# A change to a kernel

A Trainium2 kernel in raw Bass. Each change is traced through the code before it is run; then its result is given, and at the end why.

## The inputs

From the reference program:

~~~python
kernel_name = 'mk_gnn_preln_d4_gnn_r16_73e607'
~~~

The reference program's inputs, by name, type and shape:

~~~text
x: float32 [625, 512]
src: int32 [10625]
dst: int32 [10625]
edge_attr_64: float32 [10625, 64]
edge_type_2: int32 [10625]
L0_gnn_basis1: float32 [30, 512, 512]
L0_gnn_att1: float32 [2, 30]
L0_gnn_gate_w1: float32 [2, 512, 1]
L0_gnn_root1: float32 [512, 512]
L0_gnn_bias1: float32 [512]
L0_gnn_basis2: float32 [30, 512, 512]
L0_gnn_att2: float32 [2, 30]
L0_gnn_gate_w2: float32 [2, 512, 1]
L0_gnn_root2: float32 [512, 512]
L0_gnn_bias2: float32 [512]
L1_gnn_W_gcn: float32 [512, 512]
L1_gnn_b_gcn: float32 [512]
L1_gnn_W_dense: float32 [512, 512]
L1_gnn_b_dense: float32 [512]
L2_gnn_W1: float32 [1088, 512]
L2_gnn_b1: float32 [512]
L2_gnn_W2: float32 [512, 512]
L2_gnn_b2: float32 [512]
L2_gnn_W3: float32 [1024, 512]
L2_gnn_b3: float32 [512]
L2_gnn_W4: float32 [512, 512]
L2_gnn_b4: float32 [512]
L2_gnn_gamma: float32 [512]
L2_gnn_beta: float32 [512]
L3_gnn_W: float32 [512, 1024]
L3_gnn_b: float32 [512]
~~~

## The kernel

This version passes the check below. Parts that the changes do not touch are left out, as marked.

~~~python
import itertools
from contextlib import ExitStack
import numpy as np
import concourse.bass as bass
from concourse import mybir
F32 = mybir.dt.float32
F32R = mybir.dt.float32r
BF16 = mybir.dt.bfloat16
FP16 = mybir.dt.float16
I32 = mybir.dt.int32
ALU = mybir.AluOpType
ACT = mybir.ActivationFunctionType
AX_X = mybir.AxisListType.X
P = 128
N = 625
E = 10625
D = 512
ED = 64
NB = 30
NT = -(-N // P)
NP = NT * P
KT = D // P
# ... lines 23 to 40 left out
def gnn_stack(nc, a, out):
    ctx = ExitStack()
    with ctx:
# ... lines 44 to 47 left out
        def sem(name):
            if name not in sems:
                sems[name] = nc.alloc_semaphore(name)
            return sems[name]
# ... lines 52 to 64 left out
        PS = ctx.enter_context(nc.psum_tensor("PS", [P, 8, 512], F32))
# ... lines 66 to 86 left out
        gate_z, gate_e = small[:, 5, :], small[:, 6, :]
# ... lines 88 to 126 left out
        def rows_pe(pe, tag, terms, banks):
            for c in range(NT):
                if above_zero(c + 1 - len(banks)):
                    pe.wait_ge(sem(tag + "_ev"), c + 1 - len(banks))
                for n, (l, r) in enumerate(terms):
# ... lines 132 to 139 left out
        with early:
# ... lines 141 to 143 left out
            counts = [counts_rec[:, NT * NP * r:NT * NP * (r + 1)].rearrange("p (c n) -> p c n", c=NT) for r in range(2)]
            w_rel = [sb(f"w_rel{l}", [P, 2, KT, D], F32, early) for l in range(2)]
            ring1 = sb("ring1", [P, RING1, 4 * D], F32, early)
            ring2 = sb("ring2", [P, RING2, LOW * D], F32, early)
            y_more = sb("y_more", [P, 2, D], F32, early)
            stage = sb("stage", [P, STAGE, D], F32, early)
            root = sb("root", [P, KT, D], F32, early)
            rows_in = sb("rows_in", [P, 4, D], F32, early)
            packed = sb("packed", [P, NT, NP], F32, early)
            ones_part = sb("ones_part", [P, NP], F32, early)
            is_slot = sb("is_slot", [P, HOT, P], FP16, early)
            is_src = sb("is_src", [P, HOT, NP], FP16, early)
            words = sb("words", [1, SC // 8], I32, early)
            node_of_col = sb("node_of_col", [P, NP], FP16, early)
            idx = sb("idx", [P, ET, 2], I32, early)
            ends = sb("ends", [P, 2, ET], F32, early)
            kind = sb("kind", [P, ET], F32, early)
            att_col = [sb(f"att_col{l}", [QROWS, 2], F32, early) for l in range(2)]
            quarter = sb("quarter", [QROWS, 4], F32, early)
            mixer = [sb(f"mixer{l}", [QROWS, 32], F32, early) for l in range(2)]
            att2 = sb("att2", [P, 2 * NB], F32, early)
            gate_cols = sb("gate_cols", [P, KT, 4], F32, early)
            bgcn_col = sb("bgcn_col", [P, KT], F32, early)
            rec3_src = sb("rec3_src", [P, SUB, REC], F32, early)
            place = sb("place", [P, 2, ET], F32, early)
            etype = slot_row[:, 0, :]
            bgcn_rep = stage[:, 0, :].rearrange("p (k n) -> p k n", k=KT)
            shift_row = ones_part[:, 0:D]
            earlier = sb("earlier", [P, P], BF16, early)
            earlier_tile = sb("earlier_tile", [P, ET + 1], BF16, early)
            one_col = sb("one_col", [P, 1], BF16, early)
            sort_space = w_rel[1][:].rearrange("p r k o -> p (r k o)")
            sort_at = list(itertools.accumulate([0, NG * P, NG * ET, NG * (ET + 1), 2 * ET, 2 * ET, 2 * ET, 2 * SC, 2 * NG, 2 * NG, 2 * NG, NG, 2 * ET, 4 * SC, SC // 8, D // 2]))
            part = lambda j: sort_space[:, sort_at[j]:sort_at[j + 1]]
            per_tile = part(0).bitcast(BF16).rearrange("p (d k q) -> p d k q", d=2, k=NG)
            ranks = part(1).rearrange("p (k t) -> p k t", k=NG)
            in_group = part(2).bitcast(BF16).rearrange("p (d k t) -> p d k t", d=2, k=NG)
            group, slot, slot_tile = (part(j).rearrange("p (d t) -> p d t", d=2) for j in (3, 4, 5))
            chunk_f = part(6).rearrange("p (d t) -> p d t", d=2)
            tiles_of, first_tile, first_slot = (part(j).rearrange("p (d k) -> p d k", d=2) for j in (7, 8, 9))
            group_id = part(10)
            values = part(11).rearrange("p (j t) -> p j t", j=2)
            by_chunk = part(12).rearrange("p (j t) -> p j t", j=4)
            words_f, none = part(13), part(14).bitcast(BF16)
            blank = ring2[:].rearrange("p b o -> p (b o)")[:, 0:SC // 2 * REC]
            adj = ring1[:, 0:2, :].rearrange("p b o -> p (b o)")[:, 0:NT * NP].rearrange("p (c n) -> p c n", c=NT)
            w_gcnT, w_dense = (ring2[:, 4 * j:4 * j + 4, :] for j in range(2))
            all_edges = packed
            w_both = packed[:].rearrange("p c n -> p (c n)")[:, 0:KT * D].rearrange("p (k o) -> p k o", k=KT)
            w_ij = [w_rel[0][:, r, :, :] for r in range(2)]
# ... lines 194 to 199 stand in the diff
            TAIL_OF = lambda c: (5, c * TAIL) if c < 4 else (6, 0)
            SORT_RING, SORT_W = HOT * NP // (P + 2 * SC), P + 2 * SC
            hots = is_src[:].rearrange("p b n -> p (b n)")[:, 0:SORT_RING * SORT_W].rearrange("p (b n) -> p b n", b=SORT_RING)
            tails = PS[:, 5:7, :].rearrange("p b (u o) -> p (b u) o", o=TAIL)
            NCOLS = COLS1 + COLS2
            MIX_FIRST, MIX_SORT, MIX_COUNT = 2, range(2, 80, 4), tuple(t - (t == 57) for t in (1 + 33 * k // 10 for k in range(26)))
            SORT_MIXED = MIX_FIRST + len(MIX_SORT)
# ... lines 207 to 216 stand in the diff
            piece = lambda n: ("mix1", n) if n < COLS1 else ("mix2", n - COLS1)
            SUM2_BEFORE_H1 = (16, 11, 11, 11, 11)
            assert late_at[-1] == NCOLS and COLS1 < W1_BEFORE and sum(SUM2_BEFORE_H1) <= 2 * NB
            side = {}
            block = early.enter_context(nc.Block())
            @block.tensor
            def _(pe):
                def solo(name):
                    if side:
                        pe.wait_ge(sem("side_ev"), len(side))
                    side[name] = len(side)
                    return SIDE
                def turn(name, alone):
                    n = len(side)
                    pe.wait_ge(sem("side_ev"), max(n - 2, alone))
                    side[name] = n
                    return 5 + n % 3
                def sort(e):
                    pe.wait_ge(sem("one_hot"), 3 * e + 3)
                    nc.tensor.matmul(PS[:, MOVE_BANK, 0:2 * SC], hots[:, e % SORT_RING, 0:P], hots[:, e % SORT_RING, P:SORT_W],
                                     start=(e == 0), stop=(e == ET - 1), skip_group_check=True).then_inc(sem("hot_used"), 1)
                def clear(g):
                    if g:
                        pe.wait_ge(sem("packing"), NT * g)
                        pe.wait_ge(sem("packed"), NT * g)
                    else:
                        pe.wait_ge(sem("zeros"), 1)
                        pe.wait_ge(sem("rank_read"), 2)
                        pe.wait_ge(sem("by_chunk"), 4)
                    for bank in range(7):
                        nc.tensor.matmul(PS[:, bank, 0:512 if bank < 6 else TAIL], none[:, 0:P], none[:, 0:512 if bank < 6 else TAIL],
                                         start=True, stop=False, skip_group_check=True)
                def count(t, c):
                    pe.wait_ge(sem("one_hot"), 3 * ET + 2 * t + 2)
                    nc.tensor.matmul(PS[:, bass.ds(c, 1), :].rearrange("p c o -> p (c o)"), is_slot[:, t % HOT, :], is_src[:, t % HOT, 0:512],
                                     start=False, stop=False, skip_group_check=True)
                    nc.tensor.matmul(tails[:, bass.ds(c, 1), :].rearrange("p c o -> p (c o)"), is_slot[:, t % HOT, :], is_src[:, t % HOT, 512:NP],
                                     start=False, stop=False, skip_group_check=True).then_inc(sem("hot_used"), 1)
                def tile_sums():
                    pe.wait_ge(sem("in_group"), 3)
                    pe.wait_ge(sem("one_col"), 1)
                    for d in range(2):
                        for k in range(NG):
                            m = nc.tensor.matmul(PS[0:ET, SORT_BANK, d * NG + k:d * NG + k + 1], in_group[:, d, k, 0:ET], one_col[:],
                                                 start=(d == 0 and k == 0), stop=True, skip_group_check=True)
                    m.then_inc(sem("tile_sums"), 1)
                def rank(d):
                    for k in range(NG):
                        nc.tensor.matmul(PS[:, SORT_BANK, k * (ET + 1):(k + 1) * (ET + 1)], per_tile[0:ET, d, k, :], earlier_tile[0:ET, :],
                                         start=(k == 0), stop=False, skip_group_check=True)
                    nc.tensor.matmul(PS[:, SORT_BANK, 0:NG * (ET + 1)], earlier[:], in_group[:, d, :, :].rearrange("p k t -> p (k t)"),
                                     start=False, stop=True, skip_group_check=True).then_inc(sem("ranked"), 1)
                def mix(n, bank):
                    pe.wait_ge(sem(f"basis_in{slot_of[n]}"), 16 * times[n] + 16)
                    for c in range(4):
                        m = nc.tensor.matmul(PS[32 * c:32 * c + 32, bank, :], mixer[n // COLS1][:], ring1[0:QROWS, slot_of[n], c * D:(c + 1) * D],
                                             start=True, stop=True)
                    m.then_inc(sem("side_mm"), 1)
                def turn_rows(c, bank):
                    for k in range(KT):
                        m = nc.tensor.transpose(PS[:, bank, k * P:(k + 1) * P], h_rows[:, c, k * P:(k + 1) * P], ident[:])
                    m.then_inc(sem("side_mm"), 1)
                def gates(l, chunks, bank):
                    for n, c in enumerate(chunks):
                        for k in range(KT):
                            m = nc.tensor.matmul(PS[:, bank, 2 * n:2 * n + 2], hT[:, k, c * P:(c + 1) * P], gate_cols[:, k, 2 * l:2 * l + 2],
                                                 start=(n == 0 and k == 0), stop=True, skip_group_check=True)
                    m.then_inc(sem("side_mm"), 1)
                def product(c, w, bank):
                    for k in range(KT):
                        m = nc.tensor.matmul(PS[:, bank, :], hT[:, k, c * P:(c + 1) * P], w[:, k, :], start=(k == 0), stop=(k == KT - 1))
                    return m
                def root_rows(c):
                    for k in range(KT):
                        m = nc.tensor.matmul(PS[:, c, :], hT[:, k, c * P:(c + 1) * P], root[:, k, :], start=(k == 0), stop=False)
                    return m
                def gathered(c, l):
                    for m_ in range(NT):
# ... lines 295 to 301 stand in the diff
                mix(0, solo(piece(0)))
                tile_sums()
                mix(1, solo(piece(1)))
                pe.wait_ge(sem("per_tile"), 1)
                pe.wait_ge(sem("tri_in"), 32)
                rank(1)
                pe.wait_ge(sem("rank_read"), 1)
                rank(0)
                for e in range(ET):
                    sort(e)
                    if e in MIX_SORT:
                        n = MIX_FIRST + MIX_SORT.index(e)
                        mix(n, solo(piece(n)))
                    if e in T0_AT:
                        c = T0_AT.index(e)
                        pe.wait_ge(sem("ident_in"), 16)
                        pe.wait_ge(sem("norm_rows"), c + 1)
                        turn_rows(c, solo(("T0", c)))
                    if e == G0_AT:
                        pe.wait_ge(sem("gate_in"), 16)
                        gates(0, range(NT), solo("G0"))
                    if e in R0_SORT:
                        c = R0_SORT.index(e)
                        pe.wait_ge(sem("root_in"), 16)
                        product(c, root, solo(("R0", c))).then_inc(sem("side_mm"), 1)
                pe.wait_ge(sem("words"), 1)
                for t in range(NS):
                    if t % PART == 0:
                        clear(t // PART)
                    if t % 8 == 0:
                        word = pe.value_load(words[0:1, t // 8:t // 8 + 1], min_val=0, max_val=8**8 - 1)
                    count(t, (word >> 3 * (t % 8)) & 7)
                    if t in MIX_COUNT:
                        n = SORT_MIXED + MIX_COUNT.index(t)
                        mix(n, solo(piece(n)))
# ... lines 337 to 352 stand in the diff
                for c in range(NT):
                    gathered(c, 0)
                    if c:
                        pe.wait_ge(sem("h1"), c)
                        turn_rows(c - 1, turn(("T1", c - 1), alone))
                for c in range(NT):
                    if c == 1:
                        pe.wait_ge(sem("h1"), NT)
                        turn_rows(NT - 1, turn(("T1", NT - 1), alone))
                    pe.wait_ge(sem("side_ev"), side["T1", c] + 1)
                    gates(1, (c,), turn(("G1", c), alone))
                    if c == 0:
                        pe.wait_ge(sem("w_rel2_in"), 32)
                        pe.wait_ge(sem("summed2"), 2 * NB)
                    for r in range(2):
                        product(c, w_rel[1][:, r, :, :], turn(("Y1", r, c), alone)).then_inc(sem("side_mm"), 1)
                pe.wait_ge(sem("root_in"), 32)
                for c in range(NT):
                    root_rows(c)
                pe.wait_ge(sem("side_ev"), side["Y1", 1, NT - 1] + 1)
                for c in range(NT):
                    gathered(c, 1)
                    if c:
                        pe.wait_ge(sem("chunk_rows"), c)
                        turn_rows(c - 1, turn(("T2", c - 1), alone))
                pe.wait_ge(sem("all_edges"), 1)
                pairs = [(s, c) for s in range(NT) for c in range(NT)]
                for n in range(0, NT * NT, 4):
                    bank = turn(("adj", n // 4), alone)
                    for j, (s, c) in enumerate(pairs[n:n + 4]):
                        m = nc.tensor.transpose(PS[:, bank, j * P:(j + 1) * P], all_edges[:, c, s * P:(s + 1) * P], ident[:])
                    m.then_inc(sem("side_mm"), 1)
                pe.wait_ge(sem("bgcn_rep"), KT)
                pe.wait_ge(sem("dense_in"), 32)
                bank = turn("shift", alone)
                for k in range(KT):
                    m = nc.tensor.matmul(PS[:, bank, :], bgcn_rep[:, k, :], w_dense[:, k, :], start=(k == 0), stop=(k == KT - 1))
                m.then_inc(sem("side_mm"), 1)
                for i in range(KT):
                    bank = turn(("both", i), alone)
                    for k in range(KT):
                        m = nc.tensor.matmul(PS[:, bank, :], w_gcnT[:, k, i * P:(i + 1) * P], w_dense[:, k, :], start=(k == 0), stop=(k == KT - 1))
                    m.then_inc(sem("side_mm"), 1)
                pe.wait_ge(sem("chunk_rows"), NT)
                turn_rows(NT - 1, turn(("T2", NT - 1), alone))
                pe.wait_ge(sem("side_ev"), side["both", KT - 1] + 1)
                for c in range(NT):
                    pe.wait_ge(sem("side_ev"), side["T2", c] + 1)
                    product(c, w_both, turn(("YL", c), alone)).then_inc(sem("side_mm"), 1)
                pe.wait_ge(sem("adj"), NT)
                for c in range(NT):
                    pe.wait_ge(sem("x1"), c + 1)
                    for s in range(NT):
                        if c == 0:
                            pe.wait_ge(sem("side_ev"), side["YL", s] + 1)
                        m = nc.tensor.matmul(PS[:, c, :], adj[:, s, c * P:(c + 1) * P], y(0, s), start=(s == 0), stop=(s == NT - 1))
                    m.then_inc(sem("oL_mm"), 1)
                    if c >= 2:
                        pe.wait_ge(sem("chunk_rows"), NT + c - 1)
                        turn_rows(c - 2, turn(("T3", c - 2), alone))
                pe.wait_ge(sem("w_ij_in"), 32)
                for c in range(NT):
                    pe.wait_ge(sem("side_ev"), side["T3", c] + 1)
                    product(c, w_ij[0], turn(("tab0", c), alone)).then_inc(sem("side_mm"), 1)
                    pe.wait_ge(sem("x2"), c + 1)
                    product(c, w_ij[1], c).then_inc(sem("t21_mm"), 1)
                    if c + 3 < NT:
                        pe.wait_ge(sem("chunk_rows"), NT + c + 4)
                        turn_rows(c + 3, turn(("T3", c + 3), alone))
            @block.sync
            def _(sp):
                w_of = lambda name: a[name].rearrange("(k p) o -> p k o", p=P)
                def load(n):
                    if last_in[n] is not None:
                        sp.wait_ge(sem("side_mm"), side[piece(last_in[n])] + 1)
                    src = a["basis1_rows"][n] if n < COLS1 else a["basis2_rows"][n - COLS1]
                    sp.dma_start(ring1[0:QROWS, slot_of[n], :], src).then_inc(sem(f"basis_in{slot_of[n]}"), 16)
                def store(n):
                    scratch, cols, j = (w1_dram, COLS1, n) if n < COLS1 else (w2_dram, COLS2, n - COLS1)
                    sp.wait_ge(sem("side_ev"), side[piece(n + 1)] + 1)
# ... lines 433 to 442 left out
                sp.dma_start(node_of_col[:], a["in_node_of_col"].broadcast_to((P, NP))).then_inc(sem("cols_in"), 16)
                sp.dma_start(etype, a["edge_type"]).then_inc(sem("type_in"), 16)
                for l in range(2):
                    sp.dma_start(att_col[l][:], a[f"att{l + 1}_rows"]).then_inc(sem("att_in"), 16)
                sp.dma_start(quarter[:], a["in_quarter"]).then_inc(sem("att_in"), 16)
                load(0)
                sp.dma_start(slot_of_col[:], a["in_slot_of_col"].broadcast_to((P, P))).then_inc(sem("slots_in"), 16)
                sp.dma_start(earlier[:], a["in_earlier"]).then_inc(sem("tri_in"), 16)
                sp.dma_start(earlier_tile[0:ET, :], a["in_earlier_tile"]).then_inc(sem("tri_in"), 16)
                for n in range(1, RING1):
                    load(n)
                sp.dma_start(x_rows[:, 0:NT - 1, :], a["in_x"][0:(NT - 1) * P, :]
                             .rearrange("(c p) f -> p c f", p=P)).then_inc(sem("x_in"), 16)
                sp.wait_ge(sem("x_zero"), 1)
                for lo, hi in ((0, SPREAD), (SPREAD, N - (NT - 1) * P)):
                    sp.dma_start(x_rows[lo:hi, NT - 1, :], a["in_x"][(NT - 1) * P + lo:(NT - 1) * P + hi, :]).then_inc(sem("x_in"), 16)
                sp.dma_start(ident[:], a["in_ident"]).then_inc(sem("ident_in"), 16)
                sp.dma_start(gate_cols[:], a["in_gate_cols"]).then_inc(sem("gate_in"), 16)
                for n in range(RING1, COLS1 + COLS2):
                    load(n)
                    if n == W1_BEFORE:
                        for h in range(STAGE // 2):
                            sp.wait_ge(sem(f"w_out{h}"), 64 * pairs_of(h, COLS1))
                        sp.dma_start(w_rel[0][:].rearrange("p r k o -> p (r k) o"),
                                     w1_dram.rearrange("q p o -> p q o")).then_inc(sem("w_rel1_in"), 16)
                    if n % 2:
                        store(n - 5)
                    if n == 17:
                        sp.dma_start(rec3_src[:], a["edge_rec"][:, part_of(0), :]).then_inc(sem("rec3_in0"), 16)
                    if n == 13:
                        sp.dma_start(root[:], w_of("L0_gnn_root1")).then_inc(sem("root_in"), 16)
                    if 0 <= n - LOW_FROM < RING2:
                        load_low(n - LOW_FROM)
                    if n == 20:
                        sp.dma_start(rows_in[:], a["in_rows_in"].broadcast_to((P, 4 * D)).rearrange("p (r o) -> p r o", r=4)).then_inc(sem("rows_in"), 16)
                        sp.dma_start(att2[:], a["att2_row"].broadcast_to((P, 2 * NB))).then_inc(sem("att2_in"), 16)
                        sp.dma_start(bgcn_col[:], a["in_bgcn_col"]).then_inc(sem("bgcn_in"), 16)
                for n in (COLS1 + COLS2 - 4, COLS1 + COLS2 - 2):
                    store(n)
                for h in range(STAGE // 2):
                    sp.wait_ge(sem(f"w_out{h}"), 64 * pairs_of(h, COLS1 + COLS2))
                sp.wait_ge(sem("chunk_of"), 2)
                sp.wait_ge(sem("hot_used"), ET + NS)
                for r in range(2):
# ... lines 487 to 498 stand in the diff
                sp.wait_ge(sem("sorted1"), 16 * ET)
                sp.wait_ge(sem("all_edges"), 1)
                sp.wait_ge(sem("o1_mm"), NT)
                sp.dma_start(rec, rec3_dram.rearrange("(p t) w -> p t w", p=P)).then_inc(sem("rec_in"), 16)
                for c in range(NT):
                    sp.wait_ge(sem("side_ev"), side["tab0", c] + 1)
                    sp.dma_start(tables[0][0][c * P:(c + 1) * P, :], y(0, c)).then_inc(sem("tables2"), 16)
                    sp.wait_ge(sem("t21_ev"), c + 1)
                    sp.dma_start(tables[0][1][c * P:(c + 1) * P, :], y(1, c)).then_inc(sem("tables2"), 16)
                sp.wait_ge(sem("tables2"), 32 * NT)
            @block.gpsimd
            def _(pool):
                def scatter(t, rec):
                    if t:
                        pool.wait_ge(sem("sorted1"), 16 * t)
                    nc.gpsimd.indirect_dma_start(
                        out=rec3_dram, out_offset=bass.IndirectOffsetOnAxis(ap=slot_row[:, 1, t:t + 1], axis=0),
                        in_=rec, in_offset=None).then_inc(sem("sorted1"), 16)
                nc.gpsimd.memset(x_rows[:, NT - 1, :], 0.0).then_inc(sem("x_zero"), 1)
                nc.gpsimd.memset(blank, 0.0).then_inc(sem("blank"), 1)
                pool.wait_ge(sem("blank"), 1)
                pool.wait_ge(sem("side_mm"), side[piece(BLANK_AFTER)] + 1)
                for h in range(2):
                    pool.dma_start(rec3_dram.rearrange("(p t) w -> p (t w)", p=P)[:, h * SC // 2 * REC:(h + 1) * SC // 2 * REC],
                                   blank).then_inc(sem("pad_out"), 16)
                pool.dma_start(rec5_dram.rearrange("(p t) w -> p (t w)", p=P), blank[:, 0:2 * SC]).then_inc(sem("pad_out"), 16)
                def slots_of_part(p):
                    pool.wait_ge(sem(f"rec3_in{p}"), 16)
                    nc.gpsimd.tensor_scalar(rec3_src[:, :, 2], place[:, 1, part_of(p)], 1.0, None, ALU.add).then_inc(sem("rec_set"), 1)
                pool.wait_ge(sem("pad_out"), 48)
                pool.wait_ge(sem("rec_set"), 3)
                pool.wait_ge(sem("slot_row1"), 1)
                for p in range(3):
                    if p:
                        slots_of_part(p)
                        pool.wait_ge(sem("rec_set"), 3 + p)
                    for t in range(SUB):
                        scatter(SUB * p + t, rec3_src[:, t, :])
                    if p < 2:
                        pool.wait_ge(sem("sorted1"), 16 * SUB * (p + 1))
                        pool.dma_start(rec3_src[:], a["edge_rec"][:, part_of(p + 1), :]).then_inc(sem(f"rec3_in{p + 1}"), 16)
                pool.wait_ge(sem("sorted1"), 16 * ET)
                pool.wait_ge(sem("slot_row0"), 1)
            @block.vector
            def _(dve):
                def move_hots(e):
                    if e >= SORT_RING:
                        dve.wait_ge(sem("hot_used"), e - SORT_RING + 1)
                    nc.vector.tensor_scalar(hots[:, e % SORT_RING, 0:P], node_of_col[:, 0:P], slot[:, 1, e:e + 1], None,
                                            ALU.is_equal).then_inc(sem("one_hot"), 1)
                    for j, value in enumerate((values[:, 0, :], values[:, 1, :])):
# ... lines 550 to 554 left out
                    dve.wait_ge(sem("hot_used"), ET)
# ... lines 556 to 563 left out
                        dve.wait_ge(sem("hot_used"), ET + t - HOT + 1)
# ... lines 565 to 653 left out
                def unpack(g, c):
                    v, n = packed[:, c, :], NT * g + c
                    w = counts[1][:, c, :] if g == 0 else ones_part[:]
# ... lines 657 to 663 left out
                    if g == 0:
                        nc.vector.scalar_tensor_tensor(counts[0][:, c, :], w, -PACK, v, ALU.mult, ALU.add).then_inc(sem("counts"), 1)
                    else:
                        dve.wait_ge(sem("counts"), n - NT + 1)
                        nc.vector.tensor_tensor(counts[1][:, c, :], counts[1][:, c, :], w, ALU.add).then_inc(sem("ones_read"), 1)
                        nc.vector.scalar_tensor_tensor(v, w, -PACK, v, ALU.mult, ALU.add).then_inc(sem("ones_read"), 1)
                        dve.wait_ge(sem("ones_read"), 2 * (n - NT) + 2)
                        nc.vector.tensor_tensor(counts[0][:, c, :], counts[0][:, c, :], v, ALU.add).then_inc(sem("counts"), 1)
                def sum2(n):
                    b, r = n // 2, n % 2
                    dve.wait_ge(sem(f"low_in{b % RING2}"), 16 * (b // RING2) + 16)
                    w = w_rel[1][:, r, 0:LOW, :].rearrange("p k o -> p (k o)")
# ... lines 676 to 681 left out
                def gate(name, n, cols):
                    dve.wait_ge(sem("side_ev"), side[name] + 1)
                    nc.vector.tensor_scalar(gate_z[:, cols], gate_e[:, cols], 1.0, None, ALU.add).then_inc(sem("gate_sum"), 1)
                    dve.wait_ge(sem("gate_sum"), n)
                    nc.vector.reciprocal(gate_e[:, cols], gate_z[:, cols]).then_inc(sem("gate"), 1)
# ... lines 687 to 736 left out
                for t in range(NS):
# ... lines 738 to 740 left out
                    if t == 2:
                        gate("G0", 1, slice(0, 2 * NT))
# ... lines 743 to 752 left out
                for c in range(NT):
                    dve.wait_ge(sem("side_ev"), side["R0", c] + 1)
                    nc.vector.tensor_tensor(h_rows[:, c, :], h_rows[:, c, :], bias1, ALU.add).then_inc(sem("r0_bias"), 1)
                done = 0
                for c in range(NT):
# ... lines 758 to 761 left out
                    dve.wait_ge(sem("o0_mm"), c + 1)
# ... lines 763 to 765 left out
                for c in range(NT):
                    gate(("G1", c), c + 2, slice(2 * c, 2 * c + 2))
                    if c == 0:
                        for m in range(NT):
                            nc.vector.tensor_tensor(x_rows[:, m, :], x_rows[:, m, :], bias2, ALU.add).then_inc(sem("xb"), 1)
                nc.vector.tensor_tensor(all_edges[:], counts[0], counts[1], ALU.add).then_inc(sem("all_edges"), 1)
                dve.wait_ge(sem("all_edges"), 1)
                nc.vector.tensor_reduce(deg, all_edges[:], AX_X, ALU.add).then_inc(sem("deg"), 1)
                dve.wait_ge(sem("bgcn_in"), 16)
                dve.wait_ge(sem("w_rel2_in"), 32)
                for k in range(KT):
                    nc.vector.tensor_scalar(bgcn_rep[:, k, :], slot_of_col[:], 0.0, bgcn_col[:, k:k + 1], ALU.mult,
                                            ALU.add).then_inc(sem("bgcn_rep"), 1)
                dve.wait_ge(sem("deg"), 1)
                nc.vector.tensor_scalar(deg, deg, 1.0, None, ALU.add).then_inc(sem("deg"), 1)
                dve.wait_ge(sem("dinv_e"), 1)
                newton_rsqrt(dve, "dinv", 0, deg, dinv0, dtmp, dinv)
                for c in range(NT):
                    dve.wait_ge(sem("o1_mm"), c + 1)
                    dve.wait_ge(sem("xb"), c + 1)
                    nc.vector.tensor_tensor(x_rows[:, c, :], x_rows[:, c, :], PS[:, c, :], ALU.add).then_inc(sem("x1"), 1)
                    dve.wait_ge(sem("x1"), c + 1)
                    norm_chunk(0, c)
                for s in range(NT):
                    dve.wait_ge(sem("side_ev"), side["adj", (NT + 1) * s // 4] + 1)
                    own = adj[:, s, s * P:(s + 1) * P]
                    nc.vector.tensor_tensor(own, own, ident[:], ALU.add).then_inc(sem("adj"), 1)
                dve.wait_ge(sem("side_ev"), side["shift"] + 1)
                nc.vector.tensor_tensor(shift_row, shift_row, bdense_row, ALU.add).then_inc(sem("shift"), 1)
                dve.wait_ge(sem("shift"), 1)
                for c in range(NT):
                    dve.wait_ge(sem("chunk_rows"), c + 1)
                    nc.vector.tensor_tensor(x_rows[:, c, :], x_rows[:, c, :], shift_row, ALU.add).then_inc(sem("xs"), 1)
                for c in range(NT):
                    dve.wait_ge(sem("xs"), c + 1)
                    dve.wait_ge(sem("oL_mm"), c + 1)
                    if c == 0:
                        dve.wait_ge(sem("side_mm"), side["T2", NT - 1] + 1)
                    nc.vector.scalar_tensor_tensor(x_rows[:, c, :], PS[:, c, :], dinv[:, c:c + 1], x_rows[:, c, :],
                                                   ALU.mult, ALU.add).then_inc(sem("x2"), 1)
                    dve.wait_ge(sem("x2"), c + 1)
                    norm_chunk(1, c)
                for c in range(NT):
                    dve.wait_ge(sem("t21_mm"), c + 1)
                    nc.vector.tensor_tensor(y(1, c), PS[:, c, :], b1_row, ALU.add).then_inc(sem("t21_ev"), 1)
                for c in range(NT):
                    dve.wait_ge(sem("side_mm"), side["T3", c] + 1)
# ... lines 813 to 819 stand in the diff
                    return SIDE if n < alone else 5 + n % 3
                def keep_stage(name, s):
                    bank = turned(name)
                    if s >= STAGE:
                        act.wait_ge(sem(f"w_out{s // 2 % (STAGE // 2)}"), 64 * (s // STAGE))
                    nc.scalar.copy(stage[:, s % STAGE, :], PS[:, bank, :]).then_inc(sem("side_ev"), 1)
                def pack(g):
                    act.wait_ge(sem("hot_used"), ET + PART * (g + 1))
                    for c in range(NT):
                        if g:
                            act.wait_ge(sem("counts"), NT * (g - 1) + c + 1)
                        nc.scalar.copy(packed[:, c, 0:512], PS[:, c, :]).then_inc(sem("packing"), 1)
                    act.wait_ge(sem("packing"), NT * (g + 1))
                    for c in range(NT):
                        bank, at = TAIL_OF(c)
                        nc.scalar.copy(packed[:, c, 512:NP], PS[:, bank, at:at + TAIL]).then_inc(sem("packed"), 1)
                def keep_turned(name, c, relu):
                    bank = turned(name)
                    nc.scalar.activation(hT[:, :, c * P:(c + 1) * P], PS[:, bank, :].rearrange("p (k n) -> p k n", k=KT),
                                         ACT.Relu if relu else ACT.Copy).then_inc(sem("side_ev"), 1)
                def gate_exp(name, cols):
                    bank = turned(name)
                    width = cols.stop - cols.start
                    nc.scalar.activation(gate_e[:, cols], PS[:, bank, 0:width], ACT.Exp, scale=-1.0).then_inc(sem("side_ev"), 1)
                def keep_product(name, out, scale=None):
                    bank = turned(name)
                    if scale is None:
                        nc.scalar.copy(out, PS[:, bank, :]).then_inc(sem("side_ev"), 1)
                    else:
                        nc.scalar.mul(out, PS[:, bank, :], scale).then_inc(sem("side_ev"), 1)
                def norm_chunk(q, c):
                    s = NT * q + c
                    act.wait_ge(sem("chunk_var"), s + 1)
                    nc.scalar.activation(ln_var[:, c:c + 1], var_eps[:, c:c + 1], ACT.Ln).then_inc(sem("chunk_ln"), 1)
                    act.wait_ge(sem("chunk_ln"), s + 1)
                    nc.scalar.activation(rs0[:, c:c + 1], ln_var[:, c:c + 1], ACT.Exp, scale=-0.5).then_inc(sem("chunk_est"), 1)
                act.preload_act_table_set("natural_log_exp_and_others")
                for n in range(MIX_FIRST):
                    keep_stage(piece(n), n)
                for e in range(ET):
                    if e == 31:
                        norm_act(act, 0)
                    if e in MIX_SORT:
                        n = MIX_FIRST + MIX_SORT.index(e)
                        keep_stage(piece(n), n)
                    if e in T0_AT:
                        c = T0_AT.index(e)
                        keep_turned(("T0", c), c, True)
                    if e == G0_AT:
                        gate_exp("G0", slice(0, 2 * NT))
                    if e in R0_SORT:
                        c = R0_SORT.index(e)
                        keep_product(("R0", c), h_rows[:, c, :])
                for t in range(NS):
                    if t % PART == PART - 1:
                        pack(t // PART)
                    if t in MIX_COUNT:
                        n = SORT_MIXED + MIX_COUNT.index(t)
                        keep_stage(piece(n), n)
# ... lines 879 to 888 stand in the diff
                for c in range(NT):
                    if c == 1:
                        keep_turned(("T1", NT - 1), NT - 1, True)
                    gate_exp(("G1", c), slice(2 * c, 2 * c + 2))
                    act.wait_ge(sem("gate"), c + 2)
                    for r in range(2):
                        keep_product(("Y1", r, c), y(r, c), gate_e[:, 2 * c + r:2 * c + r + 1])
                act.wait_ge(sem("deg"), 2)
                nc.scalar.activation(ln_deg, deg, ACT.Ln).then_inc(sem("dinv_l"), 1)
                act.wait_ge(sem("dinv_l"), 1)
                nc.scalar.activation(dinv0, ln_deg, ACT.Exp, scale=-0.5).then_inc(sem("dinv_e"), 1)
                for c in range(NT):
                    if c < NT - 1:
                        norm_chunk(0, c)
                    if c:
                        keep_turned(("T2", c - 1), c - 1, True)
                norm_chunk(0, NT - 1)
                adj_flat = adj.rearrange("p c n -> p (c n)")
                for n in range(-(-NT * NT // 4)):
                    width = min(512, NT * NP - 512 * n)
                    bank = turned(("adj", n))
                    nc.scalar.copy(adj_flat[:, 512 * n:512 * n + width], PS[:, bank, 0:width]).then_inc(sem("side_ev"), 1)
                keep_product("shift", shift_row)
                for i in range(KT):
                    keep_product(("both", i), w_both[:, i, :])
                keep_turned(("T2", NT - 1), NT - 1, True)
                act.wait_ge(sem("dinv"), 4)
                for c in range(NT):
                    keep_product(("YL", c), y(0, c), dinv[:, c:c + 1])
                norm_chunk(1, 0)
                norm_chunk(1, 1)
                for c in range(2):
                    keep_turned(("T3", c), c, True)
                    norm_chunk(1, c + 2)
                keep_turned(("T3", 2), 2, True)
                norm_chunk(1, 4)
                for c in range(NT):
                    keep_product(("tab0", c), y(0, c))
                    if c + 3 < NT:
                        keep_turned(("T3", c + 3), c + 3, True)
        end_phase(("rec_in",))
        msg = ctx.enter_context(ExitStack())
        agg_rows = sb("agg_rows", [P, NT, D], F32, msg)
        w3 = sb("w3", [P, 2 * KT, D], F32, msg)
# ... lines 933 to 946 left out
        with p3:
# ... lines 948 to 1026 left out
            def _(dve):
# ... lines 1028 to 1071 left out
                for s in range(-1, NS + 1):
                    late_turns = list(TURNS_AFTER.get(s, ()))
# ... lines 1074 to 1128 left out
            def _(pe):
# ... lines 1130 to 1176 left out
                def turn(j):
                    if j >= NT:
                        attr_kept(j - NT)
                    for g in range(TURN_GROUP):
                        m = nc.tensor.transpose(PS[0:ED, j % NT, g * P:(g + 1) * P], rec[:, TURN_GROUP * j + g, 4:REC], ident[:])
                    m.then_inc(sem("attr_tp"), 1)
# ... lines 1183 to 1189 left out
                for j in range(TURNS_AHEAD):
                    turn(j)
                pe.wait_ge(sem("w_attr_in"), 16)
                for s in range(-1, NS + 2):
# ... lines 1194 to 1204 left out
                    for j in TURNS_AFTER.get(s, ()):
                        turn(j)
# ... lines 1207 to 1218 left out
        with p45:
# ... lines 1220 to 1446 left out
            def _(pe):
# ... lines 1448 to 1480 left out
                def turn(j):
                    pe.wait_ge(sem("is_src5"), TURN_GROUP * (j + 1))
                    if j:
                        pe.wait_ge(sem("is_srcT"), j)
                    for g in range(TURN_GROUP):
                        m = nc.tensor.transpose(PS[:, TURN_BANK, g * P:(g + 1) * P], is_src5[:, (TURN_GROUP * j + g) % HOT5, :].bitcast(F32), ident[:])
                    m.then_inc(sem("turned"), 1)
                def own(t, chunk):
# ... lines 1489 to 1492 left out
                    for n, part in enumerate((own_hi, own_lo)):
# ... lines 1494 to 1537 left out
                turn(0)
# ... lines 1539 to 1542 left out
                for s in range(NS + LAG5):
                    if s % TURN_GROUP == 1 and s // TURN_GROUP + 1 < N_TURN:
                        turn(s // TURN_GROUP + 1)
# ... lines 1546 to 1557 left out
def lay_out(inputs):
# ... lines 1559 to 1595 left out
    for n in ("L0_gnn_root1", "L0_gnn_root2", "L1_gnn_W_dense",
# ... lines 1597 to 1610 left out
~~~

## The check

Each version is built for the chip and then run in the instruction-level simulator with its race detector on. The run must end, and the outputs must be finite and agree with the reference within bounds. A version can fail by a data race, a semaphore race, a deadlock, NaN or inf, wrong values, a read of memory that it has not written, or a refusal by the build. The simulator fills memory that was never written with NaN and refuses most reads of bytes that still belong to an earlier tile. The race detector takes semaphore waits and drains, with what follows from them, as order. Queue order serves between TensorE's matmuls and transposes, except in the row-tile case below; on another engine it does not order a compute instruction's write after an earlier compute instruction's read, whatever the distance. It also counts as data races, when nothing orders them, two engines on one PSUM bank and 32-partition quadrant, reads included; two matmuls from different row tiles of one tiling mode into one bank and quadrant; and two Pool instructions in which different Q7 cores both read or both write the same 16 partitions, the cores being counted from each operand's start partition. A wait on an engine's compute instruction covers its earlier compute instructions. Most reads of SBUF or PSUM bytes last written under another tensor's name are refused, padding included.

## Change 1, to the kernel above

~~~diff
--- before.py
+++ after.py
@@ -194,6 +194,9 @@
             def y(r, c):
                 n = 2 * c + r
                 return y_more[:, n, :] if n < 2 else ring1[:, 3 - (n - 2) // 4, (n - 2) % 4 * D:((n - 2) % 4 + 1) * D]
+            def y_first(r, c):
+                n = 2 * c + r
+                return y_more[:, n, :] if n < 2 else root[:, n - 2, :] if n < 2 + KT else ring1[:, 3, (n - 2 - KT) * D:(n - 1 - KT) * D]
             bias1, bias2, bdense_row, b1_row = (rows_in[:, j, :] for j in range(4))
             deg, ln_deg, dinv0, dtmp, dinv = (small2[:, j, :] for j in range(5))
             SIDE, SORT_BANK, MOVE_BANK = 7, 5, 6
@@ -207,10 +210,12 @@
             COUNT_MIXED = SORT_MIXED + len(MIX_COUNT)
             T0_AT, G0_AT, R0_SORT, R0_COUNT = range(45, 62, 4), 67, (73, 80), (13, 28, 57)
             Y0 = [(r, c) for c in range(NT) for r in range(2)]
-            LATE = (1, 1, 1, 1, 1, 1, 1, 1, 0, 0)
+            Y0_COUNT = (63, 69, 75, 81)
+            Y0_LATE = range(len(Y0_COUNT), len(Y0))
+            LATE = (0, 0, 0, 0, 2, 2, 1, 1, 1, 1)
             late_at = [COUNT_MIXED + sum(LATE[:n]) for n in range(len(Y0) + 1)]
             LATE_MIX = {n: range(late_at[n], late_at[n + 1]) for n in range(len(Y0))}
-            slot_of = [n % 4 if n < late_at[2] else (n - late_at[2]) % 3 if n < late_at[6] else (n - late_at[6]) % 2 for n in range(NCOLS)]
+            slot_of = [n % 4 if n < late_at[2 + KT] else (n - late_at[2 + KT]) % 3 for n in range(NCOLS)]
             times = [slot_of[:n].count(slot_of[n]) for n in range(NCOLS)]
             last_in = [max((m for m in range(n) if slot_of[m] == slot_of[n]), default=None) for n in range(NCOLS)]
             W1_BEFORE, LOW_FROM, BLANK_AFTER = 37, 40, 14
@@ -295,7 +300,7 @@
                         if l == 0 and c == 0:
                             pe.wait_ge(sem("counts"), 2 * NT + m_ + 1)
                         for r in range(2):
-                            m = nc.tensor.matmul(PS[:, c, :], counts[r][:, m_, c * P:(c + 1) * P], y(r, m_),
+                            m = nc.tensor.matmul(PS[:, c, :], counts[r][:, m_, c * P:(c + 1) * P], (y if l else y_first)(r, m_),
                                                  start=(l == 0 and m_ == 0 and r == 0), stop=(m_ == NT - 1 and r == 1))
                     m.then_inc(sem(f"o{l}_mm"), 1)
                 pe.wait_ge(sem("mixer"), 4)
@@ -337,16 +342,23 @@
                     if t in R0_COUNT:
                         c = len(R0_SORT) + R0_COUNT.index(t)
                         product(c, root, solo(("R0", c))).then_inc(sem("side_mm"), 1)
-                alone = len(side) + 2 + LATE[0]
-                pe.wait_ge(sem("w_rel1_in"), 16)
-                for n, (r, c) in enumerate(Y0):
-                    if n == 2:
+                    if t in Y0_COUNT:
+                        n = Y0_COUNT.index(t)
+                        if n == 0:
+                            pe.wait_ge(sem("w_rel1_in"), 16)
+                        r, c = Y0[n]
+                        product(c, w_rel[0][:, r, :, :], solo(("Y0", r, c))).then_inc(sem("side_mm"), 1)
+                early_late = Y0_LATE[0]
+                alone = len(side) + 2 + LATE[early_late]
+                for n in Y0_LATE:
+                    r, c = Y0[n]
+                    if n == early_late + 2:
                         pe.wait_ge(sem("packed"), 3 * NT)
-                    product(c, w_rel[0][:, r, :, :], solo(("Y0", r, c)) if n < 2 else turn(("Y0", r, c), alone)).then_inc(sem("side_mm"), 1)
-                    for m in LATE_MIX.get(n, ()):
-                        if n == 1:
+                    product(c, w_rel[0][:, r, :, :], solo(("Y0", r, c)) if n < early_late + 2 else turn(("Y0", r, c), alone)).then_inc(sem("side_mm"), 1)
+                    for m in LATE_MIX[n]:
+                        if n == early_late + 1:
                             pe.wait_ge(sem("packed"), 3 * NT)
-                        mix(m, turn(piece(m), alone) if n else solo(piece(m)))
+                        mix(m, turn(piece(m), alone) if n > early_late else solo(piece(m)))
                 for c in range(NT):
                     pe.wait_ge(sem("packing"), 2 * NT + c + 1)
                 pe.wait_ge(sem("side_ev"), side["Y0", 1, NT - 1] + 1)
@@ -487,12 +499,12 @@
                     sp.dma_start(w_rel[1][:, r, LOW:KT, :], w2_dram[4 * r:4 * r + 4].rearrange("q c o -> (q c) o").rearrange("(k p) o -> p k o", p=P)).then_inc(sem("w_rel2_in"), 16)
                 for b in range(RING2, NB):
                     load_low(b)
-                sp.wait_ge(sem("side_mm"), side["R0", NT - 1] + 1)
-                sp.dma_start(root[:], w_of("L0_gnn_root2")).then_inc(sem("root_in"), 16)
                 sp.wait_ge(sem("side_mm"), side["Y0", 1, NT - 1] + 1)
                 for r in range(2):
                     sp.dma_start(w_ij[r], a["L2_gnn_W1"][r * D:(r + 1) * D, :]
                                  .rearrange("(k p) o -> p k o", p=P)).then_inc(sem("w_ij_in"), 16)
+                sp.wait_ge(sem("o0_mm"), NT)
+                sp.dma_start(root[:], w_of("L0_gnn_root2")).then_inc(sem("root_in"), 16)
                 sp.wait_ge(sem("summed2"), 2 * NB)
                 sp.dma_start(w_gcnT, a["w_gcnT"].rearrange("(k p) o -> p k o", p=P)).then_inc(sem("dense_in"), 16)
                 sp.dma_start(w_dense, w_of("L1_gnn_W_dense")).then_inc(sem("dense_in"), 16)
@@ -813,7 +825,7 @@
                     nc.vector.tensor_scalar(h_rows[:, c, :], h_rows[:, c, :], 0.0, None, ALU.max).then_inc(sem("h3"), 1)
             @block.scalar
             def _(act):
-                alone = side["Y0", 1, 0] + 1
+                alone = side["Y0", *Y0[Y0_LATE[1]]] + 1
                 def turned(name):
                     n = side[name]
                     act.wait_ge(sem("side_mm"), n + 1)
@@ -879,10 +891,15 @@
                     if t in R0_COUNT:
                         c = len(R0_SORT) + R0_COUNT.index(t)
                         keep_product(("R0", c), h_rows[:, c, :])
-                act.wait_ge(sem("gate"), 1)
-                for n, (r, c) in enumerate(Y0):
-                    keep_product(("Y0", r, c), y(r, c), gate_e[:, 2 * c + r:2 * c + r + 1])
-                    for m in LATE_MIX.get(n, ()):
+                    if t in Y0_COUNT:
+                        if t == Y0_COUNT[0]:
+                            act.wait_ge(sem("gate"), 1)
+                        r, c = Y0[Y0_COUNT.index(t)]
+                        keep_product(("Y0", r, c), y_first(r, c), gate_e[:, 2 * c + r:2 * c + r + 1])
+                for n in Y0_LATE:
+                    r, c = Y0[n]
+                    keep_product(("Y0", r, c), y_first(r, c), gate_e[:, 2 * c + r:2 * c + r + 1])
+                    for m in LATE_MIX[n]:
                         keep_stage(piece(m), m)
                 for c in range(1, NT):
                     keep_turned(("T1", c - 1), c - 1, True)
~~~

### Trace

1. The hunks in order.
 - `y_first(r, c)`: n=2c+r goes to `y_more` (n 0,1), `root[:, n-2]` (n 2..5), `ring1[:, 3, (n-6)*D]` (n 6..9).
 - Constants: `Y0_COUNT` (63,69,75,81), `Y0_LATE` = 4..9, a new `LATE`, and `slot_of` switching from 4 slots to 3 at `late_at[6]`.
 - `gathered` reads `y_first` for l=0.
 - The PE count loop issues four Y0 products with `solo`; the late loop covers n=4..9.
 - SP: the second `root` load moves after the `w_ij` loads and waits on `o0_mm`.
 - ACT: `alone`, the keeps inside the count loop, and the late loop.

2. Constants. NT=5, KT=4. `MIX_SORT` = range(2,80,4) has 20 entries, so `SORT_MIXED`=22. `MIX_COUNT` has 26 entries, so `COUNT_MIXED`=48. Old LATE sums to 8 and new LATE is 0+0+0+0+2+2+1+1+1+1 = 8. `late_at[-1]`=56=NCOLS holds by the assert on the old version. `late_at[0..4]`=48, then late_at[5]=50, [6]=52, [7]=53, [8]=54, [9]=55, [10]=56. `late_at[2+KT]`=late_at[6]=52. Pieces 0..51 use n%4; pieces 52..55 use slots 0,1,2,0. Slot 3 is last used by piece 51, which is mixed after n=5.

3. Does slot 3 of `ring1` stay free for y_first n=6..9? Piece 51 is in `LATE_MIX[5]` = 50,51. ACT writes `y_first` of n=6 after `turned(("Y0",0,3))`, which waits `side_mm` past side of Y0 n=6. PE issues n=6 after mix(51), and the Trainium skill's tensor engine page states that matmuls start and complete in program order, so mix(51) has finished reading slot 3. SP loads into slot 3 end with piece 51, whose `basis_in3` the PE waited on. This closes.

4. Is `root` free for y_first n=2..5? Root is read by `product(c, root, ...)` for R0, at sort e=73,80 and count t=13,28,57. The last is at t=57, before t=63. ACT writes n=2 at t=75 after `side_mm` of Y0 n=2, later on the PE than R0 4. Every R0 read is complete. The DMA write of root #1 was waited on by the PE. So the ACT write is ordered after reads. Names: `root[:, n-2, :]` is tile root itself, [P, KT, D], so indices 0..3 are legal.

5. Root's second load: it now waits `o0_mm` ≥ NT, meaning all `gathered(c,0)` reads of root complete. ACT writes to root precede those matmuls if the PE waited on them: `pe.wait_ge(sem("side_ev"), side["Y0",1,NT-1]+1)` covers all earlier side_ev, since ACT handles keeps in order. Chain: ACT write, side_ev, PE, o0_mm, SP. Closed. `root_in` ≥32 on PE before `root_rows`: fine if SP reaches it. Does SP block earlier? The waits before are `side["Y0",1,NT-1]`, w_ij loads, then o0_mm≥5; gathered(0) needs `counts` from DVE, `side_ev`, and h1 for T1. No dependence on later SP work is printed for those, except `load_low` feeding DVE `sum2`, which is before it. The next SP load of `w_gcnT` already waits `summed2`. DVE runs sum2 interleaved with h1; the low loads are all issued earlier. No cycle.

6. y(r, m) for l=1 still uses `ring1` slots 3, 2 and y_more: n=2..5 slot 3, n=6..9 slot 2. Y1 keeps in ACT overwrite slot 3, which held y_first n=6..9, and y_more. Are the gathered(·,0) reads done? Y1 products are issued on PE after all gathered(c,0), and ACT waits `side_mm` for them. Slot 2's last piece is 54, mixed after n=8, before Y1. Closed. Slots 0 and 1 later hold `adj`; written by ACT after turned("adj"), beyond pieces 52, 53, 55. Closed.

7. Who reads `w_rel[0]` and is it loaded by t=63? PE waits `w_rel1_in` 16 at t=63. SP issues that load at n==`W1_BEFORE`=37, after load(37), after `w_out{h}` ≥ 64*pairs_of(h, COLS1). Load 37 waits `side_mm` of piece `last_in[37]`=33. The stores preceding it: `store(n-5)` at odd n; at n=35, store(30), 30 and 31. COLS1 < W1_BEFORE by the assert. At n=37 the check runs before store(32), so COLS1 pieces are stored by pair up to 31, hence COLS1≤32. These need pieces up to 33, mixed at MIX_COUNT index 11, since 33-22=11: k=11 gives 1+363//10=37, t=37. At t=63 the PE has gone past it, so no circular wait. The stores wait `side_ev`, served by ACT in the same order. Fine.

8. Does the `w_rel[0]` reader order against other users? Y0 products still end with n=9, and SP's w_ij load waits `side["Y0",1,NT-1]`. `sort_space` lives in `w_rel[1]`, untouched here, though `none` and `words` are read in `clear`. The SP w_rel[1] load waits `hot_used` ET+NS, unchanged.

9. hT at t=63: T0 keeps happened at e=45..61 and were kept by ACT. R0 products already read hT for c=0..4 by t=57. At R0 (c) with solo, the `side_ev` wait covers all earlier sides, T0 included. Y0 n=0..3 uses c=0,1. Closed.

10. `gate_e` at t=63: ACT waits `gate` ≥1. DVE issues gate("G0",1) at t==2 of its count loop, waiting side_ev of G0, long before. Could ACT waiting at t=63 block DVE? DVE's t=2 needs ACT only in its sort loop, the G0 keep at e=67 included. Closed. The wait remains ahead of the later keeps.

11. solo bank and order. At t=63,69,75,81, do these collide with MIX_COUNT? MIX_COUNT values: k=0:1, 1:4, 2:7, 3:10, 4:14, 5:17, 6:20, 7:24, 8:27, 9:30, 10:34, 11:37, 12:40, 13:43, 14:47, 15:50, 16:53, 17:57→56, 18:60, 19:63, 20:67, 21:70, 22:73, 23:76, 24:80, 25:83. At t=63 both mix and Y0 occur. PE order: mix first, then R0, then Y0. ACT order in the loop: `MIX_COUNT` keep, R0, then Y0. Same order. NS must exceed 83, since the passing mix at 83 needs it. So 81 is reached.

12. ACT and `pack`: ACT at t%PART==PART-1 runs pack before the keeps, waiting `hot_used` ET+PART*(g+1). PE at that t issues count first, then solos; a solo waits for side_ev of earlier sides only. No cycle arises if a Y0 keep falls after pack(g). PE's `clear(g)` at t=PART*g waits `packed`; ACT's pack waits count matmuls already issued. But pack(g) also waits `counts` NT*(g-1)+c+1 from DVE unpack, whose lines are partly left out. The DVE waits in print there are on `hot_used`, `counts`, `ones_read`, `gate_sum` and G0's `side_ev`. No Y0 dependence shows there.

13. `alone`. After the count loop, len(side)=L. PE: `alone` = L+2+LATE[4] = L+4. Side order: Y0 n=4 at L, mixes 48, 49 at L+1, L+2, Y0 n=5 at L+3, then mixes 50, 51 at L+4, L+5. For n=4 the mixes use `solo` since n > early_late is false; for n=5 the product is solo (5<6) and its mixes use turn. ACT: `side["Y0", *Y0[5]]+1` = L+4. Agree. The first turn index L+4: ACT picks 5+n%3 for n ≥ alone. PE waits `side_ev` ≥ max(n-2, L+4), so all solos are evacuated. For n=L+4, waiting L+4 means side L+3 kept. Good.

14. Banks 5,6 hold count tails until pack(2). The wait `packed` ≥ 3*NT is placed at n==early_late+1=5 in each mix of LATE_MIX[5], ahead of the first turn, and again at n==6. Good: first turn index L+4 follows it. Counts of bank 7 do not meet tails. The `clear` matmuls cover banks 0..6 and SIDE=7 is apart, so Y0 in the count loop at bank 7 with start=True clears only its own bank, which the Trainium skill's PSUM page gives as the 2 KiB zero region.

15. SP order with the new late mixes. Loads: load(n) waits `last_in[n]`. load(52) slot 0: last_in is 48; 53→49; 54→50; 55→52. Old `times`, `basis_in` counts come from slot_of, consistent. PE mix(52) at n=6 needs load(52), needing mix(48) at n=4. Stores: at n odd, store(n-5): at n=53 store(48) needs side of piece 49; n=55 store(50) needs piece 51; load(55) needs mix(52). Mix(52) side L+7 needs stage free: keep_stage s=52 waits `w_out` of an earlier store (STAGE left out). Old ordering issued the same sequence of loads and stores. Load(55) waits mix(52) at n=6; PE at n=6 needs no load beyond 52. load(54) waits mix(50) at n=5, whose loads came earlier. Stage: keep_stage 52..55 needs store 52-STAGE, whose store needs keeps ≤53-STAGE. Does SP issue that store before a load that waits on it? Piece s=52 needs the store of pair 52-STAGE. With STAGE=8, that is store(44) at n=49, whose preceding load(49) waits mix(45) at t=76. Fine; smaller STAGE=4: store(48) at n=53, after load(53) waits mix(49), issued before. Fine too.

16. A new pressure: `load_low` at n from 40 and SP between use `ring2` and `blank`, untouched. DVE reads nothing from `y_first` regions in print; `bias` uses `rows_in`. DVE's R0 bias add of `h_rows` waits side R0, and gathered(0) `o0_mm` waits are unchanged. Could `h_rows` matter to the Y0 products? They read hT only. Does T1's `hT` overwrite follow the Y0 reads? turn_rows(T1) follows all Y0 on PE and ACT waits side_mm. Closed.

17. `side` as built at trace time: tensor block runs first, so ACT's `side["Y0", *...]` and SP's `side["Y0",1,4]` resolve. In DVE, `SUM2_BEFORE_H1` asserts are unchanged. `LATE_MIX[n]` has all ten keys; n=0..3 are empty so nothing is skipped. Starred subscript needs Python 3.11 only for bare unpacking in slices; the use sits inside a subscript, so on an older interpreter it would be a syntax error, which the text cannot settle. 

18. Weighing: no fault is met. The riskiest access is ACT writing `root` for n=2..5 while the second root load once could run early; it is closed by `sp.wait_ge(sem("o0_mm"), NT)`, and the slot 3 write by PE in-order completion after mix(51). The forecast is a pass, with the left-out lines of DVE and `load_low` the remaining doubt.

Verdict before the run: it passes the check (chance of passing: 83 in 100).

### Result

The version passed the check. It also gave the right result on a Trainium2 chip.

## Why change 1 passed

A near version failed with a data race:

~~~text
PsumBankConflict: PSUM bank conflict (core 0): Activation READ(PS) and the earlier PE WRITE(PS) both use PSUM bank 6, partitions 0-31, and nothing orders them: the earlier instruction is PE instruction #537 and engine Activation is only synchronized with PE instructions through #535.
Prior Instruction I-2336 :  PE Matmult out=[dt.float32@PS_set:R[PE_tmp_2334][[4096, 128], [1, 128]]] in=[dt.float16@is_src_set+3072:[[3840, 128], [1, 128]], dt.float16@is_slot_set+512:[[768, 128], [1, 128]]] start_tensor_calc=False stop_tensor_calc=False tile_size=(128, 128) tile_position=(0, 0)  update:S[hot_used]++1
[cut]
~~~

From that version to this one:

~~~diff
--- before.py
+++ after.py
@@ -826,5 +826,5 @@
             @block.scalar
             def _(act):
-                alone = side["Y0", 1, 0] + 1
+                alone = side["Y0", *Y0[Y0_LATE[1]]] + 1
                 def turned(name):
                     n = side[name]
~~~

The change could most easily have broken in bank choice. PE and ACT each decide separately which PSUM bank a side result uses, and both must switch from `SIDE` (7) to `5 + n % 3` at the same index. PE switches at `alone = len(side) + 2 + LATE[early_late]`, which is L+4 with L sides issued before the late loop. ACT's `alone = side["Y0", *Y0[Y0_LATE[1]]] + 1` is also L+4.

The near version kept `side["Y0", 1, 0] + 1`, but that product now runs at t=69, as side 55 (30 sides by the end of the sort loop, the two mixes before it included, then 21 mixes, 3 R0 and 1 Y0). ACT then switches at 56. Side 58, the Y0 product of t=75, is written to bank 7 but read by ACT from 5 + 58%3 = 6.

Bank 6 holds the count tail of c=4. The message's operands fit `count(76, ...)`: 512 = 4·128, 3072 = 4·640 + 512, and 76%6 = 4. Likely, then, the read is side 58's, ordered only through PE #535, while #537 writes bank 6. The check's rule that two engines may not share a bank and quadrant unordered decides it; the Trainium skill's PSUM page says such a collision is a hardware error. The near version on a chip: not run.

The trace in hindsight. The forecast was right. Step 13 decided it: it computed L+4 on both engines, and the near run shows what a mismatch does. Step 14 adds that bank 7 stays apart from the count tails until `packed` reaches 3*NT. Step 18 ranked the `root` reuse as riskiest; both it and the bank index are closed in the trace.

One detail of step 8 is false: `clear` reads `none` but not `words`, which is its own tensor outside `sort_space` and is read by `pe.value_load` in the count loop. The forecast does not rest on it. Step 12 rested on left-out DVE lines, step 15 on guessed values of `STAGE`, and step 7 on `COLS1`, bounded through the printed assert. The pass settles those for the checker, and step 17's doubt about the starred subscript, since the kernel was built. The chip run also gave the right result.

To carry over. When products move between a fixed-bank and a rotating-bank phase, recompute the switch index on every engine that derives it separately, with real side numbers, and check that writer and reader name the same PSUM bank.
